# A change to a kernel

A Trainium2 kernel in raw Bass. Each change is traced through the code before it is run; then its result is given, and at the end why.

## The inputs

The reference program's inputs, by name, type and shape:

~~~text
L0_attn_x: float32 [4, 1024, 256]
L0_attn_wq: float32 [256, 256]
L0_attn_bq: float32 [256]
L0_attn_wk: float32 [256, 256]
L0_attn_bk: float32 [256]
L0_attn_wv: float32 [256, 256]
L0_attn_bv: float32 [256]
L0_attn_wo: float32 [256, 256]
L0_attn_bo: float32 [256]
L0_ffn_sg_w: float32 [512, 256]
L0_ffn_su_w: float32 [512, 256]
L0_ffn_sd_w: float32 [256, 512]
L0_ffn_router_w: float32 [8, 256]
L0_ffn_routing_bias: float32 [8]
L0_ffn_wg: float32 [8, 512, 256]
L0_ffn_wu: float32 [8, 512, 256]
L0_ffn_wd: float32 [8, 256, 512]
L1_attn_Wq: float32 [256, 256]
L1_attn_bq: float32 [256]
L1_attn_Wk: float32 [256, 64]
L1_attn_bk: float32 [64]
L1_attn_Wv: float32 [256, 64]
L1_attn_bv: float32 [64]
L1_attn_Wo: float32 [256, 256]
L1_attn_bo: float32 [256]
L1_ffn_gate_w: float32 [8, 256]
L1_ffn_W1: float32 [8, 384, 256]
L1_ffn_W2: float32 [8, 256, 192]
L1_ffn_Ws1: float32 [768, 256]
L1_ffn_Ws2: float32 [256, 384]
~~~

## The kernel

This version passes the check below. Parts that the changes do not touch are left out, as marked.

~~~python
import concourse.bass as bass
from concourse import mybir
from contextlib import ExitStack, contextmanager
F32 = mybir.dt.float32
F32R = mybir.dt.float32r
BF16 = mybir.dt.bfloat16
I32 = mybir.dt.int32
ALU = mybir.AluOpType
ACT = mybir.ActivationFunctionType
AX = mybir.AxisListType
P = 128
B, N, D = 4, 1024, 256
T = B * N // P
TB = N // P
KD = D // P
EPS = 1e-5
# ... lines 17 to 22 stand in the diff
def tiles(eng, n, unroll, step):
    for u in range(unroll):
        step(u, u)
    if n > unroll:
        with eng.Fori(1, n // unroll) as k:
            for u in range(unroll):
                step(k * unroll + u, u)
# ... lines 30 to 39 left out
class Phase:
# ... lines 41 to 46 left out
    def sb(self, name, shape, dt=F32):
        return self.ctx.enter_context(self.nc.sbuf_tensor(f"{self.name}_{name}", shape, dt))
# ... lines 49 to 51 left out
    def sem(self, name):
        sem = self.nc.alloc_semaphore(f"{self.name}_{name}")
        self.taken_semaphores.append(sem)
        return sem
# ... lines 56 to 77 left out
def split_weights(core, name, parts):
    nc = core.nc
    with Phase(nc, name) as ph:
# ... lines 81 to 86 left out
        with ph.block() as block:
# ... lines 88 to 93 left out
            def _(act):
                for i, (_, high, _) in enumerate(parts):
                    act.wait_ge(loaded[i % 2], 16 * (i // 2 + 1))
                    nc.scalar.activation(high, staged(i), ACT.Copy).then_inc(high_done, 1)
            @block.vector
            def _(dve):
                for i, (_, high, low) in enumerate(parts):
                    dve.wait_ge(high_done, i + 1)
                    nc.vector.tensor_tensor(low, staged(i), high.bitcast(F32), ALU.subtract).then_inc(low_done, 1)
class Stats:
# ... lines 104 to 111 left out
    def aggregate(self, dve, at, n, times, mean, factor):
# ... lines 113 to 119 left out
        nc.vector.tensor_scalar(mean, mean, factor, None, ALU.mult).then_inc(self.mean_done, 1)
        nc.vector.scalar_tensor_tensor(out=spread, in0=spread, scalar=0.25, in1=spread, op0=ALU.mult,
                                       op1=ALU.mult).then_inc(self.summed, 1)
# ... lines 123 to 125 left out
    def rstd(self, pool, out, at, n, times, minus_half, eps_added, done):
# ... lines 127 to 129 left out
        nc.gpsimd.tensor_scalar(var, var, EPS, 1.0, ALU.add, ALU.mult).then_inc(eps_added, 1)
        pool.wait_ge(eps_added, times + 1)
        nc.gpsimd.tensor_tensor(out, var, minus_half, ALU.pow).then_inc(done, 1)
def x_statistics(core, x_dram):
    nc = core.nc
    with Phase(nc, "in") as ph:
        stats = Stats(ph, "x")
        x_in = [ph.sem(f"x_in{b}") for b in range(B)]
# ... lines 138 to 154 left out
def residual(core, name, gather=None, project=None, out_dram=None, follow=None):
    nc = core.nc
    G = 4
    NG = T // G
    LAG = 3
    with Phase(nc, name) as ph:
# ... lines 161 to 165 left out
        if gather is not None:
            r, y_rows = gather
            rows = y_rows.rearrange("j p d -> (j p) d")
# ... lines 169 to 171 left out
        if project is not None:
# ... lines 173 to 176 left out
            bias_parts = [ph.sb(f"bias_{x}", [1, D], F32R) for x in ("high", "low")]
# ... lines 178 to 183 left out
            turned, high, low, projected, kept = (ph.sem(n) for n in ("turned", "high", "low", "projected", "kept"))
        if out_dram is not None:
            stored = ph.sem("stored")
        follower = follow(ph) if follow is not None else None
        STEPS = NG + 2 if follower is None else NG + LAG + 1
# ... lines 189 to 203 left out
        with ph.block() as block:
            @block.sync
            def _(sp):
# ... lines 207 to 211 left out
                if out_dram is not None:
                    for b in range(B):
                        sp.wait_ge(x_ready, (b + 1) * TB)
                        sp.dma_start(out_dram[b, :, :, :], core.x[:, b * TB:(b + 1) * TB, :]).then_inc(stored, 16)
                    sp.wait_ge(stored, 16 * B)
# ... lines 217 to 240 left out
            def _(pe):
# ... lines 242 to 247 left out
                def turn(i, j):
# ... lines 249 to 252 left out
                    last.then_inc(turned, 1)
# ... lines 254 to 271 left out
            def _(act):
                if project is not None:
                    act.wait_ge(bias_in, 16)
                    nc.scalar.activation(bias_parts[0][:, :], bias[:, :], ACT.Copy).then_inc(bias_high, 1)
                    act.wait_ge(ones_set, 1)
                    nc.scalar.activation(ones_r[:, :], ones[:, :], ACT.Copy).then_inc(ones_kept, 1)
                def keep(i, j):
                    act.wait_ge(projected, i + 1)
                    nc.scalar.activation(core.y[:, i, :], out_ps[j][:, 0:D], ACT.Copy).then_inc(kept, 1)
                def step(g, j):
                    peeled = isinstance(g, int)
                    following = follower is not None and not (peeled and not LAG <= g < NG + LAG)
                    for t in range(G):
                        if project is not None and not (peeled and g >= NG):
                            i = g * G + t
                            act.wait_ge(turned, i + 1)
                            ge(act, projected, i - G + 1)
                            nc.scalar.activation(at_high[t][:, :, :],
                                                 turn_ps[t][:, 0:D].rearrange("p (k t) -> p k t", k=KD),
                                                 ACT.Copy).then_inc(high, 1)
# ... lines 292 to 296 left out
                        if not (peeled and not 2 <= g < NG + 2):
                            act.wait_ge(y_stats_of.mean_done, g - 1)
                            i = (g - 2) * G + t
                            nc.scalar.activation(core.y[:, i, :], core.y[:, i, :], ACT.Identity,
                                                 bias=neg_mean[:, bass.ds(i, 1)]).then_inc(centred, 1)
# ... lines 302 to 307 left out
            def _(dve):
# ... lines 309 to 343 left out
                def step(g, j):
                    peeled = isinstance(g, int)
                    before = before_of["k"] if not peeled else g // 2
# ... lines 347 to 382 left out
def linear_attention(core, qkv_high, qkv_low, bias_q_col, bias_kv_row, zero_dram):
    nc = core.nc
    G = 4
    GROUPS_B = TB // G
    with Phase(nc, "la") as ph:
# ... lines 388 to 397 left out
        kv = ph.sb("kv", [P, KD, P + HPB])
# ... lines 399 to 411 left out
        s = {n: ph.sem(n) for n in ("bias_in", "ones_set", "zeroed", "zeros_out", "masks", "xhat_done", "turned",
# ... lines 413 to 428 left out
        with ph.block() as block:
# ... lines 430 to 457 left out
            def _(dve):
# ... lines 459 to 496 left out
                def keep_kv(b):
                    dve.wait_ge(s["summed"], b * TB + TB)
                    ge(dve, s["numer"], b * TB)
                    for k in range(KD):
                        nc.vector.tensor_tensor(kv[:, k, 0:P], kv_sum[:, k, 0:P], head_mask[:, :], ALU.mult)
                        nc.vector.tensor_scalar(kv[:, k, P:P + HPB], zcol_mask[:, :], kv_sum[:, k, P:P + 1], None,
                                                ALU.mult).then_inc(s["kv_done"], 1)
# ... lines 504 to 540 left out
            def _(act):
                act.wait_ge(s["bias_in"], 32)
                def high(i, w):
                    act.wait_ge(s["turned"], i + 1)
# ... lines 545 to 552 left out
                def parts_k(i, j):
                    act.wait_ge(s["linear"], i + 1)
                    ge(act, s["k_done"], i - 1)
                    nc.scalar.activation(k_exp[j][:, :, :], kv_lin[j][:, 0:KD, 0:P], ACT.Exp).then_inc(s["expd"], 1)
# ... lines 557 to 579 left out
            def _(pe):
                def turn(i, j):
# ... lines 582 to 586 left out
                    last.then_inc(s["turned"], 1)
# ... lines 588 to 643 left out
class AttentionProjections:
    G = 4
    NG = T // G
    def __init__(self, core, ph, w_high, w_low, bias_col, q_dram, k_dram, v_all):
        self.core, self.nc = core, core.nc
        self.w_high, self.w_low, self.bias_col = w_high, w_low, bias_col
        self.q_dram, self.k_dram, self.v_all = q_dram, k_dram, v_all
        G = self.G
        self.xhat = [ph.sb(f"xhat{j}", [P, D]) for j in range(2)]
# ... lines 653 to 660 stand in the diff
        self.v_ps = ph.ps()
        self.s = {n: ph.sem(n) for n in ("bias_in", "v_cleared", "xhat_done", "turned", "xt_high", "xt_low",
                                         "projected", "linear", "part_high", "part_low", "stored", "v_turned",
                                         "v_kept")}
    def turned_tile(self, u):
        return self.turn_ps[u % 2][:, 0:D].rearrange("p (k t) -> p k t", k=KD)
    def sync_begin(self, sp):
        sp.dma_start(self.bias[:, :], self.bias_col).then_inc(self.s["bias_in"], 16)
    def sync_all(self, sp):
        s, G, q_dram, k_dram = self.s, self.G, self.q_dram, self.k_dram
        def store(g):
            sp.wait_ge(s["part_low"], g * 3 + 3)
# ... lines 673 to 681 stand in the diff
        s, v_all = self.s, self.v_all
        self.nc.gpsimd.memset(v_all[:, :, :, :], 0.0).then_inc(s["v_cleared"], 1)
        pool.wait_ge(s["v_cleared"], 1)
        self.nc.gpsimd.memset(v_all[:, :, :, DH:DH + 1], 1.0).then_inc(s["v_cleared"], 1)
    def vector_norm(self, dve, i, j):
        core, s = self.core, self.s
        ge(dve, s["turned"], i - 1)
        self.nc.vector.tensor_scalar(self.xhat[j][:, :], core.x[:, i, :], core.mean_var[:, i, 0:1],
                                     core.rstd[:, bass.ds(i, 1)], ALU.subtract, ALU.mult).then_inc(s["xhat_done"], 1)
    def vector_tile(self, dve, g, j, u):
# ... lines 692 to 698 left out
        part = slice(u * P, (u + 1) * P)
        self.nc.vector.tensor_tensor(self.xt_low[j][:, :, part], self.turned_tile(u),
                                     self.xt_high[j][:, :, part].bitcast(F32), ALU.subtract).then_inc(s["xt_low"], 1)
    def vector_rest(self, dve, g):
        s, G, nc = self.s, self.G, self.nc
        ge(dve, s["stored"], g * 96)
        if isinstance(g, int) and g == 0:
# ... lines 706 to 713 stand in the diff
                              .rearrange("p t (h d) -> p t h d", d=DH)).then_inc(s["v_kept"], 1)
    def scalar_tile(self, act, g, j, u):
        s, i = self.s, g * self.G + u
        if u == 0:
            ge(act, s["projected"], g * 3 - 3)
        act.wait_ge(s["turned"], i + 1)
        self.nc.scalar.activation(self.xt_high[j][:, :, u * P:(u + 1) * P], self.turned_tile(u), ACT.Copy)\
            .then_inc(s["xt_high"], 1)
    def scalar_rest(self, act, g):
# ... lines 723 to 725 left out
        ge(act, s["part_low"], g * 3)
        ge(act, s["stored"], g * 96)
        ge(act, s["v_turned"], g)
        for m in range(3):
            act.wait_ge(s["projected"], g * 3 + (m + 1))
# ... lines 731 to 737 stand in the diff
            for u in range(G):
                i = g * G + u
                pe.wait_ge(s["xhat_done"], i + 1)
                ge(pe, s["xt_low"], i - 1)
# ... lines 742 to 744 left out
                last.then_inc(s["turned"], 1)
# ... lines 746 to 756 left out
            pe.wait_ge(s["linear"], g * 3 + 3)
            ge(pe, s["v_kept"], g)
            for u in range(G):
                last = nc.tensor.transpose(self.v_ps[:, u * P:(u + 1) * P], self.lin[2][:, u * P:(u + 1) * P],
# ... lines 761 to 786 stand in the diff
        o_ps = ph.ps()
# ... lines 788 to 796 stand in the diff
        def unit_after(b, h):
            return (b, 1) if h == 0 else (b + 1, 0)
        def maxima_beside(step):
            at = (step + AHEAD) % (STEPS // 2)
            half = (step + AHEAD) // (STEPS // 2) + 1
            each = MAXES // STEPS
            counts = [0] + [each + 1 if x in (1, 3) else each for x in range(1, STEPS // 2)]
            start = half % 2 * (MAXES // 2) + sum(counts[:at])
            return half >= 2, list(range(start, start + counts[at]))
        EARLY = maxima_beside(0)[1][0]
# ... lines 807 to 817 stand in the diff
                    done = b * (2 * NKV) + h * NKV + kv
                    pool.wait_ge(s["o_kept"], done + 1)
                    pool.dma_start(o_dram[b, h, kv, :, :], o_sb[kv % 2][:, :]).then_inc(s[f"o_out{kv % 2}"], 16)
                def batch(b, last):
                    for h in range(2):
                        for kv in range(NKV):
# ... lines 824 to 830 stand in the diff
                    batch(b, False)
                batch(B - 1, True)
                for j in range(2):
                    pool.wait_ge(s[f"o_out{j}"], 16 * NKV * B)
            @block.sync
# ... lines 836 to 859 stand in the diff
                    sp.wait_ge(s["maxed"], b * (2 * MAXES) + MAXES + (kv + 1) * KV_MAXES)
                def batch(b, last):
                    def queries(h, kv):
                        if not last:
                            after_main(b, h, kv)
                            load_q(b + 1, h, kv)
                    def keys(kv):
                        if not last:
                            load_k(k_main, kmain_in, b + 1, kv)
                    def max_keys(kv):
                        if not last:
# ... lines 871 to 904 stand in the diff
            @block.tensor
            def _(pe):
# ... lines 907 to 930 stand in the diff
                    kv, kt = step // KT, step % KT
                    n0 = b * (2 * 4 * STEPS) + h * (4 * STEPS) + 4 * step
                    if kt == 0 and h == 0:
                        pe.wait_ge(s["v_in"], b * NKV + (kv + 1))
                    if kt == 0:
                        ge(pe, s["o_kept"], b * (2 * NKV) + h * NKV + kv)
                    for g in range(GROUPS):
                        pe.wait_ge(s["expd"], n0 + (g + 1))
                        last = nc.tensor.matmul(o_ps[32 * g:32 * g + 32, :], v_now[:, kt, kv, :],
                                                probs[(4 * step + g) % 8][:, :], start=(kt == 0), stop=(kt == KT - 1),
                                                tile_position=(0, 32 * g))
                    last.then_inc(s["weighted"], 1)
                def unit(b, h, first=False, last=False):
                    for step in range(STEPS):
                        kv, kt = step // KT, step % KT
                        ahead, maxes = maxima_beside(step)
                        owner = unit_after(b, h) if ahead else (b, h)
# ... lines 948 to 970 stand in the diff
                        if step == STEPS - AHEAD and not last:
                            turn_maxima(*owner, 0)
                        for m in maxes:
                            maximum(*owner, m)
                    if last:
                        weigh(b, h, STEPS - 1)
                for m in range(MAXES // 2):
                    maximum(0, 0, m)
# ... lines 979 to 985 stand in the diff
                batch(0, first=True)
                with pe.Fori(1, B - 1) as b:
                    batch(b)
                batch(B - 1, last=True)
            @block.scalar
            def _(act):
                def unit(b, h):
                    for step in range(STEPS):
                        for g in range(GROUPS):
                            n = 4 * step + g
                            count = b * (2 * 4 * STEPS) + h * (4 * STEPS) + n
# ... lines 997 to 1003 stand in the diff
                    unit(b, 1)
                batch(0)
                with act.Fori(1, B) as b:
                    batch(b)
            @block.vector
# ... lines 1009 to 1024 stand in the diff
                    ge(dve, s[f"o_out{kv % 2}"], (b * NKV + h * (NKV // 2) + kv // 2) * 16)
                    nc.vector.tensor_copy(o_sb[kv % 2][:, :], o_ps[:, :]).then_inc(s["o_kept"], 1)
                def unit(b, h, first=False, last=False):
                    for step in range(STEPS):
                        ahead, maxes = maxima_beside(step)
                        owner = unit_after(b, h) if ahead else (b, h)
                        if last and ahead:
                            maxes = []
                        if maxes:
                            maximum(*owner, maxes.pop(0))
                        if step == 0:
                            if not first:
                                keep_o(*unit_before(b, h), NKV - 1)
# ... lines 1038 to 1059 left out
def attention_normalised(core, o_dram):
    nc = core.nc
    U = 2 * B
    with Phase(nc, "an") as ph:
# ... lines 1064 to 1066 left out
        loaded = [ph.sem(f"loaded{j}") for j in range(NKV)]
        s = {n: ph.sem(n) for n in ("turned", "recip_done", "done")}
        with ph.block() as block:
            @block.sync
            def _(sp):
                def unit(u, _):
                    for kv in range(NKV):
                        ge(sp, s["turned"], u * NKV + (kv - NKV + 1))
                        sp.dma_start(o_in[kv][:, :], o_dram[u, kv, :, :]).then_inc(loaded[kv], 16)
                tiles(sp, U, 1, unit)
            @block.tensor
            def _(pe):
                def unit(u, _):
                    for kv in range(NKV):
# ... lines 1081 to 1085 left out
                        last.then_inc(s["turned"], 1)
                tiles(pe, U, 1, unit)
            @block.vector
            def _(dve):
                def unit(u, _):
                    for kv in range(NKV):
                        dve.wait_ge(s["turned"], u * NKV + (kv + 1))
                        ps = turn_ps[kv][:, :].rearrange("p (q g c) -> p q g c", q=4, g=GROUPS)
                        nc.vector.reciprocal(recip[kv][:, :, :], ps[:, :, :, DH]).then_inc(s["recip_done"], 1)
                        dve.wait_ge(s["recip_done"], u * NKV + (kv + 1))
                        nc.vector.tensor_tensor(
                            core.y[:, bass.ds(u * 4, 4), kv * 64:(kv + 1) * 64]
                            .rearrange("p q (g d) -> p q g d", g=GROUPS),
                            ps[:, :, :, 0:DH], recip[kv][:, :, :].unsqueeze(3).to_broadcast([P, 4, GROUPS, DH]),
# ... lines 1100 to 1106 stand in the diff
H_SCALE = 16.0
def split_scaled(core, name, parts):
    nc = core.nc
    with Phase(nc, name) as ph:
        stage = ph.sb("stage", [P, 2, 2048])
# ... lines 1112 to 1117 left out
        with ph.block() as block:
# ... lines 1119 to 1124 left out
            def _(act):
                for i, (_, high, _) in enumerate(parts):
                    act.wait_ge(loaded[i % 2], 16 * (i // 2 + 1))
                    nc.scalar.activation(high, staged(i), ACT.Copy, scale=W_SCALE).then_inc(high_done, 1)
            @block.vector
            def _(dve):
                for i, (_, high, low) in enumerate(parts):
                    dve.wait_ge(high_done, i + 1)
                    nc.vector.scalar_tensor_tensor(out=low, in0=staged(i), scalar=W_SCALE, in1=high,
                                                   op0=ALU.mult, op1=ALU.subtract).then_inc(low_done, 1)
class Weights:
    def __init__(self, ph, n, F):
        self.n, self.F, self.KF = n, F, -(-F // P)
        self.up = [ph.sb(f"up_{x}", [P, n, KD, 2 * F], F16) for x in ("high", "low")]
        self.down = [ph.sb(f"down_{x}", [P, n, self.KF, D], F16) for x in ("high", "low")]
    def rows(self, k):
# ... lines 1141 to 1148 left out
    def part_source(self, up_dram, down_dram, e, u):
        if u < 2:
            return up_dram[e, u * P:(u + 1) * P, :].unsqueeze(1)
        rows = self.KF // 2 * P
        source = down_dram[e, 0:rows, :] if u == 2 else down_dram[e, rows:self.F, :]
        return source.rearrange("(k p) d -> p k d", p=self.part_shape(u)[0])
    def part(self, half, e, u):
        if u < 2:
            return self.up[half][:, bass.ds(e, 1), u, :].rearrange("p e f -> p (e f)")
        at = slice(0, self.KF // 2) if u == 2 else slice(self.KF // 2, self.KF)
        return self.down[half][0:self.part_shape(u)[0], bass.ds(e, 1), at, :].rearrange("p e k d -> p (e k d)")
    def parts(self, up_dram, down_dram):
        F = self.F
# ... lines 1162 to 1173 left out
def shared_expert(core, name, w, x_rows, slots_of, w_next, next_dram):
    nc = core.nc
    F, KF = w.F, w.KF
    n = T
    UNROLL = T // E
# ... lines 1179 to 1181 left out
    with Phase(nc, name) as ph:
        x_in = [ph.sb(f"x_in{j}", [P, D]) for j in range(2)]
        xt = [[ph.sb(f"xt_{x}{j}", [P, KD, P], F16) for x in ("high", "low")] for j in range(2)]
        gate = [ph.sb(f"gate{j}", [P, KF * P]) for j in range(2)]
        hidden = [ph.sb(f"hidden{j}", [P, KF * P]) for j in range(2)]
        ht = [[ph.sb(f"ht_{x}{j}", [P, KF * P], F16) for x in ("high", "low")] for j in range(2)]
# ... lines 1188 to 1197 left out
        def staged_part(u):
            rows, cols = w_next.part_shape(u)
# ... lines 1200 to 1214 left out
        with ph.block() as block:
            @block.sync
            def _(sp):
                for e in range(E):
                    for u in range(UNROLL):
                        ge(sp, next_low, e * UNROLL + u - 1)
                        source = w_next.part_source(*next_dram, e, u)
# ... lines 1222 to 1234 left out
            def _(act):
                def high(i, j):
                    act.wait_ge(s["x_turned"], i + 1)
                    ge(act, s["lined"], i - 1)
                    nc.scalar.activation(xt[j][0][:, :, :], xt_ps[j][:, 0:D].rearrange("p (k t) -> p k t", k=KD),
                                         ACT.Copy).then_inc(s["xt_high"], 1)
# ... lines 1241 to 1245 left out
                def hidden_high(i, j):
                    act.wait_ge(s["hidden_done"], i + 1)
                    ge(act, s["downed"], i - 1)
                    nc.scalar.activation(ht[j][0][:, :], hidden[j][:, :], ACT.Copy).then_inc(s["h_high"], 1)
# ... lines 1250 to 1266 left out
            def _(dve):
# ... lines 1268 to 1273 left out
                def low(i, j):
                    dve.wait_ge(s["xt_high"], i + 1)
                    ge(dve, s["lined"], i - 1)
                    nc.vector.tensor_tensor(xt[j][1][:, :, :], xt_ps[j][:, 0:D].rearrange("p (k t) -> p k t", k=KD),
                                            xt[j][0][:, :, :], ALU.subtract).then_inc(s["xt_low"], 1)
                def multiply(i, j):
# ... lines 1280 to 1282 left out
                    nc.vector.scalar_tensor_tensor(out=hidden[j][:, :], in0=lin_ps[j][:, 0:KF * P],
                                                   scalar=H_SCALE / W_SCALE, in1=gate[j][:, :], op0=ALU.mult,
                                                   op1=ALU.mult).then_inc(s["hidden_done"], 1)
# ... lines 1286 to 1299 left out
                def slot(k, u):
                    i, j = k * UNROLL + u, u % 2
                    half = k * (UNROLL // 2) + u // 2
# ... lines 1303 to 1363 left out
def routed_experts(core, name, w, x_rows, y_rows, expert_of):
    nc = core.nc
    F, KF = w.F, w.KF
    n = SLOT_TILES
    with Phase(nc, name) as ph:
        x_in = [ph.sb(f"x_in{j}", [P, D]) for j in range(2)]
        xt = [[ph.sb(f"xt_{x}{j}", [P, KD, P], F16) for x in ("high", "low")] for j in range(2)]
        gate = [ph.sb(f"gate{j}", [P, F]) for j in range(2)]
        hidden = [ph.sb(f"hidden{j}", [P, F]) for j in range(2)]
        ht = [[ph.sb(f"ht_{x}{j}", [P, KF, P], F16) for x in ("high", "low")] for j in range(2)]
# ... lines 1374 to 1394 left out
        with ph.block() as block:
# ... lines 1396 to 1482 left out
            def _(pe):
# ... lines 1484 to 1517 left out
                def down(i, j, e):
                    pe.wait_ge(s["ht_low"], i + 1)
                    ge(pe, s["y_done"], i - 1)
                    three(y_ps[j][:, 0:D], lambda a, k: ht[j][a][0:w.rows(k), k, :],
                          lambda b, k: w.down[b][0:w.rows(k), e, k, :], KF).then_inc(s["downed"], 1)
# ... lines 1523 to 1547 left out
def route(core, name, r, normalise, bias_row):
    nc = core.nc
    with Phase(nc, name) as ph:
# ... lines 1551 to 1557 left out
        both = ph.sb("both", [P, T, E])
        before = ph.sb("before", [P, P])
# ... lines 1560 to 1579 left out
        with ph.block() as block:
# ... lines 1581 to 1585 left out
            def _(pool):
                nc.gpsimd.memset(ones[:, :], 1.0).then_inc(masks, 1)
                nc.gpsimd.memset(before[:, :], 1.0).then_inc(masks, 1)
# ... lines 1589 to 1603 left out
            def _(act):
                act.wait_ge(exp_ready, 1)
                nc.scalar.activation(expd[:, :, :], shifted[:, :, :], ACT.Exp).then_inc(exp_done, 1)
            @block.vector
            def _(dve):
# ... lines 1609 to 1632 left out
                if normalise:
                    nc.vector.tensor_scalar(shifted[:, :, :], top[:, :, :], -1.0, None, ALU.mult).then_inc(exp_ready, 1)
# ... lines 1635 to 1641 left out
                else:
                    nc.vector.tensor_tensor(shifted[:, :, :], top[:, :, :], top[:, :, 0:1].to_broadcast([P, T, E]),
                                            ALU.subtract).then_inc(exp_ready, 1)
# ... lines 1645 to 1682 left out
def router_logits(core, name, router, logits):
    nc = core.nc
    G = 2
    NG = T // G
    with Phase(nc, name) as ph:
        xhat = [ph.sb(f"xhat{j}", [P, G, D]) for j in range(2)]
        xt = [[ph.sb(f"xt_{x}{j}", [P, G * KD, P], F16) for x in ("high", "low")] for j in range(2)]
        turn_ps = [ph.ps() for j in range(2)]
        logit_ps = ph.ps()
        s = {n: ph.sem(n) for n in ("xhat_done", "turned", "high", "low", "logged", "kept")}
        with ph.block() as block:
            @block.tensor
            def _(pe):
                def turn(g, j):
# ... lines 1697 to 1703 left out
                    last.then_inc(s["turned"], 1)
# ... lines 1705 to 1728 left out
            def _(act):
                def high(g, j):
                    act.wait_ge(s["turned"], g + 1)
                    ge(act, s["logged"], g - 1)
                    nc.scalar.activation(xt[j][0][:, :, :], turn_ps[j][:, :].rearrange("p (k t) -> p k t", t=P),
                                         ACT.Copy).then_inc(s["high"], 1)
                tiles(act, NG, 2, high)
            @block.vector
            def _(dve):
# ... lines 1738 to 1744 left out
                def low(g, j):
                    dve.wait_ge(s["high"], g + 1)
                    ge(dve, s["logged"], g - 1)
                    nc.vector.tensor_tensor(xt[j][1][:, :, :], turn_ps[j][:, :].rearrange("p (k t) -> p k t", t=P),
                                            xt[j][0][:, :, :], ALU.subtract).then_inc(s["low"], 1)
# ... lines 1750 to 1763 left out
                nc.vector.tensor_scalar(logits[:, :, :], logit_ps[:, 0:T * E].rearrange("p (t e) -> p t e", e=E),
                                        1.0 / W_SCALE, None, ALU.mult).then_inc(s["kept"], 1)
# ... lines 1766 to 1775 left out
                    router = [pl.sb(f"router_{x}", [P, KD, E], F16) for x in ("high", "low")]
# ... lines 1777 to 1785 left out
def build(nc, a, out):
    ctx = ExitStack()
    with ctx:
        Phase.taken_semaphores = []
        core = Core(nc, ctx)
# ... lines 1791 to 1793 left out
        x_rows = nc.dram_tensor("x_rows", (SLOT_TILES, P, D), F32, kind="Internal").ap()
        y_rows = nc.dram_tensor("y_rows", (SLOT_TILES, P, D), F32, kind="Internal").ap()
        x_statistics(core, x_dram)
        with Phase(nc, "w0") as ph:
# ... lines 1798 to 1801 left out
            parts = []
            for k in range(KD):
                parts.append((a["qkv0"][k * P:(k + 1) * P, :], qkv_high[:, k, :], qkv_low[:, k, :]))
                parts.append((a["L0_attn_wo"][k * P:(k + 1) * P, :], wo_high[:, k, :], wo_low[:, k, :]))
# ... lines 1806 to 1815 stand in the diff
            with Phase(nc, "w2") as pw:
                high = pw.sb("high", [P, KD, 3 * P], F32R)
                low = pw.sb("low", [P, KD, 3 * P], F32R)
                split_weights(core, "w2s", [(a["qkv1"][k * P:(k + 1) * P, :], high[:, k, :], low[:, k, :])
# ... lines 1820 to 1826 stand in the diff
            high = pw.sb("high", [P, KD, D], F32R)
            low = pw.sb("low", [P, KD, D], F32R)
            split_weights(core, "w3s", [(a["wo1"][k * P:(k + 1) * P, :], high[:, k, :], low[:, k, :])
                                        for k in range(KD)])
# ... lines 1831 to 1874 left out
~~~

## The check

Each version is built for the chip and then run in the instruction-level simulator with its race detector on. The run must end, and the outputs must be finite and agree with the reference within bounds. A version can fail by a data race, a semaphore race, a deadlock, NaN or inf, wrong values, a read of memory that it has not written, or a refusal by the build. The simulator fills memory that was never written with NaN and refuses most reads of bytes that still belong to an earlier tile.

## Change 1, to the kernel above

~~~diff
--- before.py
+++ after.py
@@ -17,6 +17,9 @@
 HEADS, DH = 16, 16
 HPB = P // DH
 NKV, GROUPS = 4, 4
+F16 = mybir.dt.float16
+QK_SCALE = 8.0
+MAX_SCALE = 1024.0
 def ge(eng, sem, value):
     if not (isinstance(value, int) and value <= 0):
         eng.wait_ge(sem, value)
@@ -653,8 +656,8 @@
         self.xt_high = [ph.sb(f"xt_high{j}", [P, KD, G * P], F32R) for j in range(2)]
         self.xt_low = [ph.sb(f"xt_low{j}", [P, KD, G * P], F32R) for j in range(2)]
         self.lin = [ph.sb(f"lin{m}", [P, G * P]) for m in range(3)]
-        self.high = [ph.sb(f"high{m}", [P, G * P], F32R) for m in range(3)]
-        self.low = [ph.sb(f"low{m}", [P, G * P], F32R) for m in range(3)]
+        self.high = [ph.sb(f"high{m}", [P, G * P], F16) for m in range(3)]
+        self.low = [ph.sb(f"low{m}", [P, G * P], F16) for m in range(3)]
         self.bias = ph.sb("bias", [P, 3])
         self.turn_ps = [ph.ps() for j in range(2)]
         self.proj_ps = [ph.ps() for m in range(3)]
@@ -673,9 +676,8 @@
             cols = bass.ds(g * (G * P), G * P)
             for part, source in ((0, self.high), (1, self.low)):
                 for m in range(2):
-                    sp.dma_start(q_dram[part, m * P:(m + 1) * P, cols], source[m][:, :].bitcast(F32))\
-                        .then_inc(s["stored"], 16)
-                sp.dma_start(k_dram[part, :, cols], source[2][0:64, :].bitcast(F32)).then_inc(s["stored"], 16)
+                    sp.dma_start(q_dram[part, m * P:(m + 1) * P, cols], source[m][:, :]).then_inc(s["stored"], 16)
+                sp.dma_start(k_dram[part, :, cols], source[2][0:64, :]).then_inc(s["stored"], 16)
         tiles(sp, self.NG, 2, lambda g, u: store(g))
         sp.wait_ge(s["stored"], 96 * self.NG)
     def gpsimd_begin(self, pool):
@@ -706,8 +708,9 @@
             dve.wait_ge(s["v_cleared"], 2)
         for m in range(3):
             dve.wait_ge(s["part_high"], g * 3 + (m + 1))
-            nc.vector.tensor_tensor(self.low[m][:, :], self.lin[m][:, :], self.high[m][:, :].bitcast(F32),
-                                    ALU.subtract).then_inc(s["part_low"], 1)
+            nc.vector.scalar_tensor_tensor(out=self.low[m][:, :], in0=self.lin[m][:, :], scalar=QK_SCALE,
+                                           in1=self.high[m][:, :], op0=ALU.mult, op1=ALU.subtract)\
+                .then_inc(s["part_low"], 1)
         dve.wait_ge(s["v_turned"], g + 1)
         nc.vector.tensor_copy(self.v_all[:, bass.ds(g * G, G), :, 0:DH],
                               self.v_ps[:, :].rearrange("p (t f) -> p t f", t=G)[:, :, 64:128]
@@ -731,7 +734,8 @@
             nc.scalar.activation(self.lin[m][:, :], self.proj_ps[m][:, :], ACT.Identity, bias=self.bias[:, m:m + 1])\
                 .then_inc(s["linear"], 1)
             act.wait_ge(s["linear"], g * 3 + (m + 1))
-            nc.scalar.activation(self.high[m][:, :], self.lin[m][:, :], ACT.Copy).then_inc(s["part_high"], 1)
+            nc.scalar.activation(self.high[m][:, :], self.lin[m][:, :], ACT.Copy, scale=QK_SCALE)\
+                .then_inc(s["part_high"], 1)
     def tensor_all(self, pe):
         core, nc, s, G = self.core, self.nc, self.s, self.G
         def group(g, j):
@@ -761,26 +765,26 @@
                                            core.ident[:, :])
             last.then_inc(s["v_turned"], 1)
         tiles(pe, self.NG, 2, group)
-def softmax_attention(core, q_dram, k_dram, v_all, negmax_dram, o_dram):
+def softmax_attention(core, q_dram, k_dram, v_all, o_dram):
     nc = core.nc
     QU = N // 2
     QT = QU // P
     KT = N // P
-    ROWS = 4 * DH
+    ROWS = 3 * DH
+    SIDES = (0, 64)
     STEPS = NKV * KT
     MAXES = HEADS * QT
     KV_MAXES = GROUPS * QT
     AHEAD = 4
     HALF = HEADS // 2
     with Phase(nc, "sa") as ph:
-        q_stack = [ph.sb(f"q_stack{h}", [P, HEADS, QU], F32R) for h in range(2)]
-        k_max = ph.sb("k_max", [ROWS, NKV, N], F32R)
-        k_main = ph.sb("k_main", [P, NKV, N], F32R)
+        q_stack = [ph.sb(f"q_stack{h}", [P, HEADS, QU], F16) for h in range(2)]
+        k_max = ph.sb("k_max", [P, NKV, N], F16)
+        k_main = ph.sb("k_main", [P, NKV, N], F16)
         v_now = ph.sb("v_now", [P, KT, NKV, 32])
         probs = [ph.sb(f"probs{j}", [P, QU]) for j in range(8)]
-        negmax = [ph.sb(f"negmax{h}", [P, QT, HEADS]) for h in range(2)]
-        turned_high = ph.sb("turned_high", [HALF, QU], F32R)
-        turned_low = ph.sb("turned_low", [HALF, QU], F32R)
+        row_max = [ph.sb(f"row_max{h}", [P, QT, HEADS]) for h in range(2)]
+        max_row = ph.sb("max_row", [HALF, QU], F16)
         o_sb = [ph.sb(f"o_sb{j}", [P, QU]) for j in range(2)]
         st_ps = [ph.ps() for j in range(3)]
         mx_ps = [ph.ps(2) for j in range(2)]
@@ -788,9 +792,9 @@
         q_in = [[ph.sem(f"q_in{h}{kv}") for kv in range(NKV)] for h in range(2)]
         kmax_in = [ph.sem(f"kmax_in{kv}") for kv in range(NKV)]
         kmain_in = [ph.sem(f"kmain_in{kv}") for kv in range(NKV)]
-        neg_in = [[ph.sem(f"neg_in{h}{half}") for half in range(2)] for h in range(2)]
+        max_in = [[ph.sem(f"max_in{h}{half}") for half in range(2)] for h in range(2)]
         s = {n: ph.sem(n) for n in ("pads", "v_in", "max_scored",
-                                    "maxed", "turned", "t_high", "t_low", "neg_out", "scored",
+                                    "maxed", "turned", "max_kept", "scored",
                                     "expd", "weighted", "o_kept", "o_out0", "o_out1")}
         def unit_before(b, h):
             return (b, 0) if h == 1 else (b - 1, 1)
@@ -807,11 +811,8 @@
         with ph.block() as block:
             @block.gpsimd
             def _(pool):
-                for q in q_stack:
-                    nc.gpsimd.memset(q[64:P, :, :].bitcast(F32), 0.0).then_inc(s["pads"], 1)
-                nc.gpsimd.memset(k_main[64:P, :, :].bitcast(F32), 0.0).then_inc(s["pads"], 1)
-                pool.wait_ge(s["pads"], 3)
-                nc.gpsimd.memset(k_main[64:66, :, :].bitcast(F32), 1.0).then_inc(s["pads"], 1)
+                for side in SIDES:
+                    nc.gpsimd.memset(k_main[side + 32:side + 64, :, :], -MAX_SCALE).then_inc(s["pads"], 1)
                 def load_v(b, kv):
                     nc.gpsimd.tensor_copy(v_now[:, :, kv, :], v_all[:, bass.ds(b * KT, KT), kv, :]).then_inc(s["v_in"], 1)
                 def store_o(b, h, kv):
@@ -824,7 +825,7 @@
                             store_o(b, h, kv)
                             if h == 1 and not last:
                                 load_v(b + 1, kv)
-                pool.wait_ge(s["pads"], 4)
+                pool.wait_ge(s["pads"], 2)
                 for kv in range(NKV):
                     load_v(0, kv)
                 with pool.Fori(0, B - 1) as b:
@@ -836,24 +837,23 @@
             def _(sp):
                 def load_q(b, h, kv):
                     heads = slice(kv * GROUPS, (kv + 1) * GROUPS)
-                    for r, part in enumerate((0, 1, 0, 1)):
-                        sp.dma_start(q_stack[h][r * DH:(r + 1) * DH, heads, :].bitcast(F32),
-                                     q_dram[part, kv * GROUPS * DH:(kv + 1) * GROUPS * DH,
-                                            bass.ds(b * N + h * QU, QU)]
-                                     .rearrange("(h d) t -> d h t", d=DH)).then_inc(q_in[h][kv], 16)
+                    for side in SIDES:
+                        for r, part in enumerate((0, 0, 1)):
+                            sp.dma_start(q_stack[h][side + r * DH:side + (r + 1) * DH, heads, :],
+                                         q_dram[part, kv * GROUPS * DH:(kv + 1) * GROUPS * DH,
+                                                bass.ds(b * N + h * QU, QU)]
+                                         .rearrange("(h d) t -> d h t", d=DH)).then_inc(q_in[h][kv], 16)
                 def load_k(dst, sems, b, kv):
-                    for r, part in enumerate((0, 0, 1, 1)):
-                        sp.dma_start(dst[r * DH:(r + 1) * DH, kv, :].bitcast(F32),
-                                     k_dram[part, kv * DH:(kv + 1) * DH, bass.ds(b * N, N)]).then_inc(sems[kv], 16)
-                def put_negmax(b, h, half):
-                    unit = b * 2 + h
+                    for side in SIDES:
+                        for r, part in enumerate((0, 1, 0)):
+                            sp.dma_start(dst[side + r * DH:side + (r + 1) * DH, kv, :],
+                                         k_dram[part, kv * DH:(kv + 1) * DH, bass.ds(b * N, N)]).then_inc(sems[kv], 16)
+                def put_maxima(b, h, half):
                     heads = slice(half * HALF, (half + 1) * HALF)
-                    sp.wait_ge(s["t_low"], unit * 2 + (half + 1))
-                    sp.dma_start(negmax_dram[unit, 0, heads, :], turned_high[:, :].bitcast(F32)).then_inc(s["neg_out"], 16)
-                    sp.dma_start(negmax_dram[unit, 1, heads, :], turned_low[:, :].bitcast(F32)).then_inc(s["neg_out"], 16)
-                    sp.wait_ge(s["neg_out"], unit * 64 + (half + 1) * 32)
-                    sp.dma_start(q_stack[h][64:66, heads, :].bitcast(F32), negmax_dram[unit, :, heads, :])\
-                        .then_inc(neg_in[h][half], 16)
+                    sp.wait_ge(s["max_kept"], b * 4 + (h * 2 + half + 1))
+                    for side in SIDES:
+                        sp.dma_start(q_stack[h][side + ROWS:side + ROWS + 1, heads, :], max_row[:, :])\
+                            .then_inc(max_in[h][half], 16)
                 def after_main(b, h, kv):
                     sp.wait_ge(s["scored"], b * (2 * 4 * STEPS) + h * (4 * STEPS) + (kv + 1) * (4 * KT))
                 def after_maxima(b, kv):
@@ -871,34 +871,34 @@
                             after_maxima(b, kv)
                             load_k(k_max, kmax_in, b + 1, kv)
                     queries(0, 0)
-                    put_negmax(b, 0, 1)
+                    put_maxima(b, 0, 1)
                     queries(0, 1)
                     max_keys(0)
                     queries(0, 2)
                     max_keys(1)
-                    put_negmax(b, 1, 0)
+                    put_maxima(b, 1, 0)
                     queries(0, 3)
                     max_keys(2)
                     queries(1, 0)
                     keys(0)
                     max_keys(3)
-                    put_negmax(b, 1, 1)
+                    put_maxima(b, 1, 1)
                     queries(1, 1)
                     keys(1)
                     queries(1, 2)
                     keys(2)
                     if not last:
-                        put_negmax(b + 1, 0, 0)
+                        put_maxima(b + 1, 0, 0)
                     queries(1, 3)
                     keys(3)
                 for kv in range(NKV):
                     load_k(k_max, kmax_in, 0, kv)
                     load_q(0, 0, kv)
+                sp.wait_ge(s["pads"], 2)
                 for kv in range(NKV):
                     load_k(k_main, kmain_in, 0, kv)
                     load_q(0, 1, kv)
-                sp.wait_ge(s["pads"], 4)
-                put_negmax(0, 0, 0)
+                put_maxima(0, 0, 0)
                 with sp.Fori(0, B - 1) as b:
                     batch(b, False)
                 batch(B - 1, True)
@@ -907,24 +907,24 @@
                 def maximum(b, h, m):
                     count = b * (2 * MAXES) + h * MAXES + m
                     if m % KV_MAXES == 0:
-                        pe.wait_ge(q_in[h][m // KV_MAXES], b * 64 + 64)
+                        pe.wait_ge(q_in[h][m // KV_MAXES], b * 96 + 96)
                         if h == 0:
-                            pe.wait_ge(kmax_in[m // KV_MAXES], b * 64 + 64)
+                            pe.wait_ge(kmax_in[m // KV_MAXES], b * 96 + 96)
                     ge(pe, s["maxed"], count - 1)
                     if m % (MAXES // 2) == 0:
-                        ge(pe, s["t_low"], b * 4 + h * 2 + m // (MAXES // 2))
+                        ge(pe, s["max_kept"], b * 4 + h * 2 + m // (MAXES // 2))
                     head, qt = m // QT, m % QT
-                    for half in range(2):
+                    for half, side in enumerate(SIDES):
                         last = nc.tensor.matmul(mx_ps[m % 2][:, half * 512:(half + 1) * 512],
-                                                q_stack[h][0:ROWS, head, qt * P:(qt + 1) * P],
-                                                k_max[:, head // GROUPS, half * 512:(half + 1) * 512],
+                                                q_stack[h][side:side + ROWS, head, qt * P:(qt + 1) * P],
+                                                k_max[side:side + ROWS, head // GROUPS, half * 512:(half + 1) * 512],
                                                 start=True, stop=True)
                     last.then_inc(s["max_scored"], 1)
                 def turn_maxima(b, h, half):
                     pe.wait_ge(s["maxed"], b * (2 * MAXES) + h * MAXES + (half + 1) * (MAXES // 2))
                     for qt in range(QT):
                         last = nc.tensor.transpose(mx_ps[0][0:HALF, qt * P:(qt + 1) * P],
-                                                   negmax[h][:, qt, half * HALF:(half + 1) * HALF],
+                                                   row_max[h][:, qt, half * HALF:(half + 1) * HALF],
                                                    core.ident[:, :])
                     last.then_inc(s["turned"], 1)
                 def weigh(b, h, step):
@@ -948,23 +948,24 @@
                         if last and ahead:
                             maxes = []
                         if step % (STEPS // 2) == 0:
-                            pe.wait_ge(neg_in[h][step // (STEPS // 2)], b * 16 + 16)
+                            pe.wait_ge(max_in[h][step // (STEPS // 2)], b * 32 + 32)
                         if kt == 0 and h == 0:
-                            pe.wait_ge(kmain_in[kv], b * 64 + 64)
+                            pe.wait_ge(kmain_in[kv], b * 96 + 96)
                         for g in range(GROUPS):
-                            if g == 2 and maxes:
-                                maximum(*owner, maxes.pop(0))
-                            if g == 3:
+                            if g == 2:
+                                if maxes:
+                                    maximum(*owner, maxes.pop(0))
                                 if step >= 1:
                                     weigh(b, h, step - 1)
                                 elif not first:
                                     weigh(*unit_before(b, h), STEPS - 1)
                             n = 4 * step + g
                             count = b * (2 * 4 * STEPS) + h * (4 * STEPS) + n
+                            rows = slice(SIDES[g % 2], SIDES[g % 2] + ROWS + 1)
                             ge(pe, s["expd"], count - (1 if n < 2 else 2))
                             nc.tensor.matmul(st_ps[n % 3][:, :],
-                                             k_main[:, kv, kt * P:(kt + 1) * P],
-                                             q_stack[h][:, kv * GROUPS + g, :], start=True, stop=True)\
+                                             k_main[rows, kv, kt * P:(kt + 1) * P],
+                                             q_stack[h][rows, kv * GROUPS + g, :], start=True, stop=True)\
                                 .then_inc(s["scored"], 1)
                         if step == STEPS // 2 - AHEAD:
                             turn_maxima(b, h, 1)
@@ -979,7 +980,6 @@
                 turn_maxima(0, 0, 0)
                 for m in range(MAXES // 2, EARLY):
                     maximum(0, 0, m)
-                pe.wait_ge(s["pads"], 4)
                 def batch(b, first=False, last=False):
                     unit(b, 0, first=first)
                     unit(b, 1, last=last)
@@ -997,7 +997,8 @@
                             act.wait_ge(s["scored"], count + 1)
                             if g == 0:
                                 ge(act, s["weighted"], b * (2 * STEPS) + h * STEPS + step - 1)
-                            nc.scalar.activation(probs[n % 8][:, :], st_ps[n % 3][:, :], ACT.Exp, scale=0.25)\
+                            nc.scalar.activation(probs[n % 8][:, :], st_ps[n % 3][:, :], ACT.Exp,
+                                                 scale=0.25 / (QK_SCALE * QK_SCALE))\
                                 .then_inc(s["expd"], 1)
                 def batch(b):
                     unit(b, 0)
@@ -1009,16 +1010,19 @@
             def _(dve):
                 def maximum(b, h, m):
                     dve.wait_ge(s["max_scored"], b * (2 * MAXES) + h * MAXES + (m + 1))
-                    nc.vector.tensor_reduce(negmax[h][:, m % QT, m // QT:m // QT + 1], mx_ps[m % 2][:, :], AX.X,
-                                            ALU.max, negate=True).then_inc(s["maxed"], 1)
+                    nc.vector.tensor_reduce(row_max[h][:, m % QT, m // QT:m // QT + 1], mx_ps[m % 2][:, :], AX.X,
+                                            ALU.max).then_inc(s["maxed"], 1)
                 def maxima_parts(b, h, half):
                     before = b * 4 + (h * 2 + half)
                     dve.wait_ge(s["turned"], before + 1)
-                    ge(dve, s["neg_out"], before * 32)
-                    nc.vector.tensor_copy(turned_high[:, :], mx_ps[0][0:HALF, 0:QU]).then_inc(s["t_high"], 1)
-                    dve.wait_ge(s["t_high"], before + 1)
-                    nc.vector.tensor_tensor(turned_low[:, :], mx_ps[0][0:HALF, 0:QU],
-                                            turned_high[:, :].bitcast(F32), ALU.subtract).then_inc(s["t_low"], 1)
+                    if half == 1:
+                        dve.wait_ge(max_in[h][0], b * 32 + 32)
+                    elif h == 1:
+                        dve.wait_ge(max_in[0][1], b * 32 + 32)
+                    else:
+                        ge(dve, max_in[1][1], b * 32)
+                    nc.vector.tensor_scalar(max_row[:, :], mx_ps[0][0:HALF, 0:QU], 1.0 / MAX_SCALE, None, ALU.mult)\
+                        .then_inc(s["max_kept"], 1)
                 def keep_o(b, h, kv):
                     done = b * (2 * NKV) + h * NKV + kv
                     dve.wait_ge(s["weighted"], b * (2 * STEPS) + h * STEPS + (kv + 1) * KT)
@@ -1100,7 +1104,6 @@
                             ALU.mult).then_inc(s["done"], 1)
                 tiles(dve, U, 1, unit)
                 dve.wait_ge(s["done"], U * NKV)
-F16 = mybir.dt.float16
 E = 8
 SLOT_TILES = 2 * T + E
 W_SCALE = 64.0
@@ -1806,10 +1809,9 @@
             split_weights(core, "w0s", parts)
             linear_attention(core, qkv_high, qkv_low, a["bias_q0"], a["bias_kv0"], x_rows)
             residual(core, "wo0", project=(wo_high, wo_low, a["bias_o0"]))
-        q_dram = nc.dram_tensor("q_scratch", (2, D, B * N), F32, kind="Internal").ap()
-        k_dram = nc.dram_tensor("k_scratch", (2, NKV * DH, B * N), F32, kind="Internal").ap()
+        q_dram = nc.dram_tensor("q_scratch", (2, D, B * N), F16, kind="Internal").ap()
+        k_dram = nc.dram_tensor("k_scratch", (2, NKV * DH, B * N), F16, kind="Internal").ap()
         o_dram = nc.dram_tensor("o_scratch", (2 * B, NKV, P, N // 2), F32, kind="Internal").ap()
-        negmax_dram = nc.dram_tensor("negmax_scratch", (2 * B, 2, HEADS, N // 2), F32, kind="Internal").ap()
         with mixture(core, nc, "m0", 512, 512, True, a["router0"], a["bias_r0"], a["up0s"], a["down0s"], a["up0"],
                      a["down0"], x_rows, y_rows) as r, Phase(nc, "v") as ph:
             v_all = ph.sb("v_all", [P, T, NKV, 32])
@@ -1820,7 +1822,7 @@
                                             for k in range(KD)])
                 residual(core, "m0g", gather=(r, y_rows), follow=lambda phase: AttentionProjections(
                     core, phase, high, low, a["bias_qkv1"], q_dram, k_dram, v_all))
-            softmax_attention(core, q_dram, k_dram, v_all, negmax_dram,
+            softmax_attention(core, q_dram, k_dram, v_all,
                               o_dram.rearrange("(b h) k p t -> b h k p t", h=2))
         attention_normalised(core, o_dram)
         with Phase(nc, "w3") as pw:
~~~

### Trace

1. The hunks in order.
 - `F16`, `QK_SCALE`, `MAX_SCALE` move or appear near the top.
 - `self.high`/`self.low` become F16; `store` drops the bitcasts.
 - `vector_rest` forms low as `lin*8 - high`; the scalar side writes high with `scale=QK_SCALE`.
 - `softmax_attention` loses `negmax_dram`; `ROWS` is 48; `SIDES` is (0, 64). `q_stack`, `k_max`, `k_main` become F16 with 128 partitions; `row_max` and `max_row` replace `negmax` and the turned pair.
 - Semaphores: `max_in` replaces `neg_in`, `max_kept` replaces `t_high`, `t_low`, `neg_out`.
 - Pool: two memsets of `k_main`, `pads` reaches 2.
 - Sync: six DMAs per `load_q` and `load_k`; `put_maxima` copies SBUF to SBUF.
 - PE: counts 96 and 32, sided rows, `weigh` at g == 2, the wait on `pads` removed.
 - ACT: a new Exp scale. DVE: a maximum without negation, new waits in `maxima_parts`.
 - The DRAM scratch becomes F16, `negmax_dram` goes, and the caller matches.

2. Are the high and low parts right? ACT writes `high = fp16(8*lin)` after `linear`; DVE waits `part_high` and computes `8*lin - high`. Both inputs are SBUF tiles starting at partition 0, so the different-quadrant hazard is absent. The output is F16 in SBUF, not PSUM. The stores move F16 to F16 scratch, so no cast falls on the sync queue, which the Trainium skill forbids. The count stays six DMAs, 96 per group.

3. Which rows hold what? At side 0, q rows 0..15, 16..31, 32..47 are high, high, low; k rows are high, low, high. The products are high·high + high·low + low·high; only low·low is lost, about 2^-22 relative. Side 64 repeats this at 64..111. Row 48 (112) of q holds `max/1024`; row 48 of k_main holds -1024. The sum is `score - 1024*fp16(max/1024)`, scaled by 64, and Exp uses 0.25/64. Rounding shifts every key of a query alike, so normalisation removes it. The sign is right with `negate` gone.

4. Who writes row 48 of `k_main` first, and does a load destroy it? The memsets cover 32..63 and 96..127. `load_k` writes through 47 and 111, overwriting the lower half of each padded range. Sync has `sp.wait_ge(s["pads"], 2)` before the first `load_k(k_main, ...)`, so the memset precedes the DMA. PE lost its `pads` wait, but waits `kmain_in[kv] >= 96`, incremented by DMAs issued after that sync wait. The order is carried through.

5. Is unwritten memory read? `maximum` reads `side:side + 48` of q_stack and k_max, all loaded. Scoring reads 49 rows: 48 loaded plus the max row, guarded by `max_in`. Rows 49..63 of q_stack are unwritten and outside `rows`. The old zero memsets are no longer needed.

6. DMA counts. `load_q`: 2 sides × 3 = 6 × 16 = 96; PE waits `b*96 + 96`. `load_k`: 96 likewise. `put_maxima`: 2 × 16 = 32; PE waits `b*32 + 32`. For b = 0, 1, 3 the targets are 96, 192, 384. A reload waits for `scored` or `maxed` of the same keys, which PE reaches after its wait, so no later increment helps fill an earlier target.

7. `max_row` is one buffer; can DVE overwrite it while a DMA reads? (b,0,1) waits `max_in[0][0] >= b*32+32`; (b,1,0) waits `max_in[0][1]`; (b,1,1) waits `max_in[1][0]`; (b+1,0,0) waits `max_in[1][1] >= (b+1)*32`. Each names the preceding put, both DMAs included. Put (b,h,half) waits `max_kept >= 4b+2h+half+1`, the right count.

8. Do these waits close a cycle? Put (b,0,1) follows `queries(0, 0)`, which needs step 7 scored; its turn comes at PE step 12, and PE needs it at 16. Put (b,1,0) follows `max_keys(1)`, needing maxed 128b+96; those maxima run in steps 13 to 27, and the turn is at 28. Put (b,1,1) follows `max_keys(3)`, whose maxima end by step 11 of unit 1. DVE needs it around step 28. No cycle appears, although the DVE lines past 1037 are left out.

9. Does a put overwrite a row still being scored? Put (b+1,0,0) comes after `queries(0, 3)` waited for all of unit (b,0). Put (b,1,0) comes after the previous batch's `queries(1, 3)`. Closed.

10. Two row tiles may now run together on PE. The Trainium skill's PSUM page says different row tiles may not write one bank at once. In `maximum` the halves use columns 0..511 and 512..1023 of a two-bank tile, hence different banks. Scoring writes `st_ps[n % 3]`: n = 0, 1, 2 use sides 0, 1, 0. n = 3 reuses bank 0 from the other side, but waits expd >= 1, so n = 0 was consumed. At the middle, n = 65 waits for 63, covering n = 62. `maximum` m waits maxed >= m-1, so m-2 is consumed. `turn_maxima` waits for all maxima of its half, and the next half's first m waits `max_kept`, at even m on `mx_ps[0]`. `weigh` keeps full rows into `o_ps`. No collision.

11. `weigh` at g == 2: step 1 calls weigh(0), needing expd 4; scores 0..5 are issued, so it can be met. ACT at step 2 needs weighted >= 1, given at PE step 1. DVE at step 0 takes one maximum, then `keep_o`; PE takes one maximum, then weigh. The orders agree.

12. Operand legality. K of 48 or 49 starts at 0 or 64, both legal row positions; lhs and rhs share the start. The tile position is not written there; the skill ties it to the operands' start partition. The memsets start at 32 and 96. `max_row` is a DVE read of PSUM into SBUF. One oddity: `put_maxima` gives a destination of [1, 8, 512] and a source of [8, 512]. Element counts and order agree (4096), yet whether the builder accepts unequal ranks is not shown. The skill does not say, so this stays a risk, not a finding.

13. Weighing: space falls, every renamed semaphore has matching counts, and each reuse has a wait. The riskiest new access is the two-row-tile scoring into `st_ps`, closed by `ge(pe, s["expd"], count - (1 if n < 2 else 2))`. The remaining doubt is the rank mismatch in the DMA. The forecast is a pass.

Verdict before the run: it passes the check (chance of passing: 75 in 100).

### Result

The version passed the check. It also gave the right result on a Trainium2 chip.

## Why change 1 passed

A near version failed with a data race:

~~~text
RaceCondition: Serialization hazard (Pool instruction with Q7 core 0 writing SBUF partitions 32-47 then Pool instruction with Q7 core 2 writing SBUF partitions 32-47): the earlier instruction is Pool instruction #279 and engine Pool is only synchronized with Pool instructions through #278 when the current instruction issues; two Q7 cores both reading, or both writing, the same 16 SBUF partitions at the same time can corrupt data and hang the Pool engine (seen on trn2 hardware). Make the Pool engine wait for the earlier instruction's completion before it issues the current one.
Earlier instruction:
[cut]
~~~

From that version to this one:

~~~diff
--- before.py
+++ after.py
@@ -826,4 +826,5 @@
                             if h == 1 and not last:
                                 load_v(b + 1, kv)
+                pool.wait_ge(s["pads"], 2)
                 for kv in range(NKV):
                     load_v(0, kv)
~~~

The place that the near version broke is on the Pool engine. The two memsets `k_main[side + 32:side + 64, :, :]` start at partitions 32 and 96. `load_v` then copies into `v_now[:, :, kv, :]`, starting at partition 0. The tiles differ, but a Pool instruction's Q7 cores are counted from its operand's start partition. Core 0 therefore writes 32-47 in the first memset, and core 2 writes 32-47 in the copy. The second memset meets the copy likewise: core 0 against core 6 on 96-111.

The line that keeps them apart is `pool.wait_ge(s["pads"], 2)`. Both memsets increment `pads` by 1, so 2 means both are complete. The kernel before had `pool.wait_ge(s["pads"], 4)` in the same place.

The near version differs by that one line only. Its message names core 0 then core 2 writing partitions 32-47, with Pool synchronized only through #278 when #279 was the earlier write. Core 0 on 32-47 means a start at 32, which is the first memset, and core 2 on 32-47 means a start at 0, which is a `load_v` copy; the printed part of the message does not name them.

The rule is the message's: two Q7 cores both writing the same 16 partitions at once can corrupt data and hang Pool. The GPSIMD page supports it by saying that consecutive Pool instructions are no barrier between cores. This version also gave the right result on the chip.

The trace in hindsight. The trace's waits and counts recount correctly, but none of its steps reaches the place the near version broke. Step 4 follows the memsets only to the sync queue's DMAs and to PE, and step 12 notes "The memsets start at 32 and 96" without setting them against the next Pool instruction, `load_v`. Step 1 omits that the Pool wait went from 4 to 2. Step 13's "riskiest new access", scoring into `st_ps`, is a real risk with a sound closing line.

The result settles step 12's doubt: the builder accepts the DMA with a [1, 8, 512] destination and an [8, 512] source. Step 8 rested partly on left-out DVE lines; the run ended, so no deadlock occurred.

To carry over. When a change moves the start partition of a Pool memset, count the Q7 cores from that start and check that a completion wait or an explicit drain separates it from the next Pool instruction in which a different core writes the same 16 partitions, even where the tiles differ.
